# A change to a kernel

A Trainium2 kernel in raw Bass. Each change is traced through the code before it is run; then its result is given, and at the end why.

## The inputs

From the reference program:

~~~python
kernel_name = 'mk_gps_d2_gnn_r16_cf0e25'
~~~

The reference program's inputs, by name, type and shape:

~~~text
x: float32 [3125, 256]
src: int32 [100000]
dst: int32 [100000]
edge_weight: float32 [100000]
L0_gnn_eps: float32 [1]
L0_gnn_W1: float32 [256, 512]
L0_gnn_b1: float32 [512]
L0_gnn_W2: float32 [512, 256]
L0_gnn_b2: float32 [256]
L0_gnn_gamma: float32 [256]
L0_gnn_beta: float32 [256]
L0_mix_t: float32 [4]
L0_mix_w_qkv: float32 [256, 384]
L0_mix_mem_kv: float32 [2, 4, 32, 4]
L0_mix_w_out: float32 [128, 256]
L0_mix_b_out: float32 [256]
L0_mix_g_out: float32 [256]
L0_mix_g_pre: float32 [256]
L0_ffn_Wg: float32 [8, 256]
L0_ffn_bg: float32 [8]
L0_ffn_W1: float32 [8, 1024, 256]
L0_ffn_b1: float32 [8, 1024]
L0_ffn_W2: float32 [8, 256, 1024]
L0_ffn_b2: float32 [8, 256]
L1_gnn_W1: float32 [256, 256]
L1_gnn_b1: float32 [256]
L1_gnn_W2: float32 [256, 256]
L1_gnn_b2: float32 [256]
L1_mix_w_qkv: float32 [1536, 256]
L1_mix_w_out: float32 [256, 512]
L1_mix_b_out: float32 [256]
L1_ffn_Wr: float32 [256, 8]
L1_ffn_W1s: float32 [256, 1024]
L1_ffn_b1s: float32 [1024]
L1_ffn_W2s: float32 [1024, 256]
L1_ffn_b2s: float32 [256]
L1_ffn_W1p: float32 [8, 256, 1024]
L1_ffn_b1p: float32 [8, 1024]
L1_ffn_W2p: float32 [8, 1024, 256]
L1_ffn_b2p: float32 [8, 256]
~~~

## The kernel

This version passes the check below. Parts that the changes do not touch are left out, as marked.

~~~python
from contextlib import ExitStack
import concourse.bass as bass
from concourse import mybir
F32 = mybir.dt.float32
I32 = mybir.dt.int32
BF16 = mybir.dt.bfloat16
F32R = mybir.dt.float32r
ALU = mybir.AluOpType
ACT = mybir.ActivationFunctionType
AX = mybir.AxisListType.X
AXY = mybir.AxisListType.XY
N = 3125
D = 256
T = 25
G = 7
NP = T * 128
LAST = N - (T - 1) * 128
# ... lines 18 to 22 left out
WG = 13
FIRSTS = 784
WN = WG * 128
# ... lines 26 to 29 left out
SURE = 2 * N // 256 + 1
# ... lines 31 to 48 left out
    def add(self, ins):
        self.n += 1
        ins.then_inc(self.sem, 1)
# ... lines 52 to 54 left out
def program(nc, ctx, a, out):
    at, sems = {}, {}
    def S(name):
        if name not in sems:
            sems[name] = ctx.enter_context(nc.semaphore(name))
        return sems[name]
# ... lines 61 to 73 left out
    X = sb("X", [128, T, D])
# ... lines 75 to 85 left out
    CB = sb("CB", [128, 128 * 4 + 8 + 1 + 32 + WG + 128 + T + 2])
# ... lines 87 to 89 left out
    w2h = CB[:, 553:553 + WG]
    iota = CB[:, 553 + WG:681 + WG]
    number = CB[:, 681 + WG:681 + WG + T]
    none = [CB[:, 681 + WG + T + q:682 + WG + T + q] for q in range(2)]
# ... lines 94 to 107 left out
    gprec, gb1, gb2, epsc, scalec = cols[:, 10:12], cols[:, 12:14], cols[:, 14:16], cols[:, 16:17], cols[:, 17:18]
    rows = sb("rows", [128, 3 * D + 8])
    bout0, gout0, bout1 = rows[:, 0:D], rows[:, D:2 * D], rows[:, 2 * D:3 * D]
    bg = rows[:, 3 * D:3 * D + 8]
    small = sb("small", [128, 1000])
    memk = small[:, 900:904]
    memkT = sb("memkT", [4, 128])
    memvT = sb("memvT", [4, 129])
    flagi = sb("flagi", [1, 1], I32)
    yob = [sb(f"yo{i}", [128, 2, D]) for i in range(2)]
    tei = sb("tei", [1, NSLOT], I32)
    filled = sb("filled", [1, 2 * NSLOT], I32)
    slot_i = sb("slot_i", [128, 2 * NSLOT], I32)
    slot_p = sb("slot_p", [128, 2 * NSLOT])
    slot_q = sb("slot_q", [128, 2 * NSLOT], I32)
    bankt = [ctx.enter_context(nc.psum_tensor(f"bank{i}", [128, 512], F32)) for i in range(8)]
    B = [b[:, :] for b in bankt]
    h_all = H[:, :, :].rearrange("p c n -> p (c n)")
    x_all = X[:, :, :].rearrange("p t d -> p (t d)")
    r1_all = R1[:, :, :].rearrange("p a n -> p (a n)")
    sc_all = SC[:, :, :].rearrange("p a n -> p (a n)")
    wide_wb = nc.alloc_sbuf_tensor_at("wide_wb", [128, 12000], F32, offset=at["WB"])
    firsts = WB[:, 0:784].bitcast(I32)
    firstf = WB[:, 784:1568]
    below = WB[:, 1568:1568 + WG * 392].bitcast(BF16).rearrange("p (g n) -> p g n", g=WG)
    rowi = r1_all[:, 0:WN].bitcast(I32).rearrange("p (g n) -> p g n", g=WG)
    rowf = DR[:, 0:WN].rearrange("p (g n) -> p g n", g=WG)
    edges = h_all[:, 0:3 * WN].rearrange("p (g n k) -> p g n k", g=WG, k=3)
    edges_i = h_all[:, 0:3 * WN].bitcast(I32).rearrange("p (g n k) -> p g n k", g=WG, k=3)
    edst, esrc = edges_i[:, :, :, 0], edges_i[:, :, :, 1]
    wrel, wlo, eew = edges[:, :, :, 0], edges[:, :, :, 1], edges[:, :, :, 2]
    wok, whii = (t.rearrange("p (g n) -> p g n", g=WG) for t in (r1_all[:, 0:WN], wide_wb[:, 8540:8540 + WN]))
    wkey = wok
    wprod = [wide_wb[:, i:i + 128] for i in range(2944, 2944 + 2 * WN, 128)]
    pick = small[:, 0:92]
    cnt4, row4, beg4 = (pick[:, i * WG:(i + 1) * WG] for i in range(3))
    row4i, beg4i = (pick[:, i * WG:(i + 1) * WG].bitcast(I32) for i in (3, 4))
    inside, goodc, middle = pick[:, 65:66], pick[:, 66:67], pick[:, 67:68]
    ALL_INSIDE = float(2 * EDGES - 128 * WN)
    deg2 = small[:, 970:970 + 2 * WG].rearrange("p (g r) -> p g r", r=2)
    def keys(t, o):
        return t[:, o:o + WINDOWS].bitcast(BF16).rearrange("p (w two) -> p w two", two=2)
    lo2, key2 = keys(DR, 1600), keys(DR, 0)
    PARTS = 3
    parts2 = [t[:, o:o + PARTS * n].bitcast(BF16).rearrange("p (w k two) -> p w k two", k=PARTS, two=2)
              for t, o, n in ((WB, 6400, 512), (r1_all, 2528, 512), (r1_all, 0, 512), (r1_all, 1536, WINDOWS - 1536))]
    left = [WB[:, 6400 + WINDOWS:6400 + WINDOWS + 512], h_all[:, 3 * WN:3 * WN + 512],
            WB[:, 6400 + WINDOWS:6400 + WINDOWS + 512], r1_all[:, 1853:2365]]
    iota16 = r1_all[:, 1764:1828].bitcast(BF16)
    slot16 = r1_all[:, 1828:1853].bitcast(BF16)
    zero = wa[:, :]
    def loads_act(e):
        e.dma_start(CB[:, :], a["consts"]).then_inc(S("consts"), 16)
        e.dma_start(firsts, a["first"].partition_broadcast(128)).then_inc(S("first"), 16)
# ... lines 162 to 169 stand in the diff
        e.dma_start(wo0, a["m_wout"]).then_inc(S("w_in"), 16)
        e.dma_start(bout0, a["m_bout"].partition_broadcast(128)).then_inc(S("w_in"), 16)
        e.dma_start(gout0, a["m_gout"].partition_broadcast(128)).then_inc(S("w_in"), 16)
        e.dma_start(memk, a["m_mk"]).then_inc(S("w_in"), 16)
# ... lines 174 to 179 stand in the diff
        e.dma_start(w2, a["g_w2"].rearrange("(c p) n -> p c n", p=128)).then_inc(S("w_late"), 16)
        e.dma_start(wg[0][:, :, :], a["f0_wg"].rearrange("p (c n) -> p c n", c=2)).then_inc(S("w_late"), 16)
        e.dma_start(wg[1][:, :, :], a["f1_wg"].rearrange("p (c n) -> p c n", c=2)).then_inc(S("w_late"), 16)
        e.dma_start(gc[0][:, :, :], a["c_w1"].rearrange("(c p) n -> p c n", p=128)).then_inc(S("w_late"), 16)
        e.dma_start(gc[1][:, :, :], a["c_w2"].rearrange("(c p) n -> p c n", p=128)).then_inc(S("w_late"), 16)
        e.dma_start(bout1, a["l_bout"].partition_broadcast(128)).then_inc(S("w_late"), 16)
        e.dma_start(bg, a["f0_bg"].partition_broadcast(128)).then_inc(S("w_late"), 16)
    PADS = [d[NP + 128 * q:NP + 128 * (q + 1), :] for d in (XD, Y, out) for q in range(2)]
    UNCOVERED = NP - 8 * OCTETS
    NF = len(PADS) + 1
    BACK = [0, 2, 4, 9, 17, T]
    def back_of(g):
        return slice(BACK[g], BACK[g + 1])
    def out_landed(i):
        return 16 * ((i % 4 == 0) + i // 4 + 1)
    def zero_sp(e):
        e.wait_ge(S("set"), 2)
        for view in PADS:
            e.dma_start(view, zero[:, 0:D]).then_inc(S("fill"), 16)
        e.dma_start(AW[:, 8 * OCTETS:NP].rearrange("(h p) d -> p h d", p=128),
                    zero[:, 0:T * UNCOVERED].rearrange("p (h d) -> p h d", d=UNCOVERED)).then_inc(S("fill"), 16)
    def sets_dve(e, c):
        e.memset(X[:, T - 1, :], 0.0).then_inc(S("set"), 1)
        e.memset(zero, 0.0).then_inc(S("set"), 1)
        e.memset(memvT[:, 128:129], 1.0).then_inc(S("set"), 1)
        e.memset(ones[:, :], 1.0).then_inc(S("set"), 1)
        c.add(e.memset(middle, -1.5))
        e.wait_ge(S("consts"), 16)
        c.add(e.tensor_copy(iota16, iota))
        c.add(e.tensor_scalar(slot16, iota[:, 0:2 * T], 1.0, None, ALU.add))
    COUNTED = 7
    def windows_dve(e, c):
        e.wait_ge(S("first"), 16)
        e.tensor_copy(firstf, firsts).then_inc(S("set"), 1)
        e.wait_ge(S("set"), 5)
        for g in range(COUNTED):
# ... lines 216 to 222 stand in the diff
        c.wait()
        e.tensor_copy(row4i, row4).then_inc(S("rows"), 1)
    def windows_act(e):
        e.wait_ge(S("consts"), 16)
        e.wait_ge(S("set"), 5)
        for g in range(COUNTED, WG):
            e.activation(below[:, g, :], firstf, ACT.Sign, scale=-1.0, bias=w2h[:, g:g + 1],
                         accum_out=cnt4[:, g:g + 1]).then_inc(S("mix0_act"), 1)
    def begins_dve(e, c):
        e.wait_ge(S("drow"), 16 * WG)
        for g in range(WG):
            c.add(e.tensor_scalar(rowf[:, g, :], rowi[:, g, :], w2h[:, g:g + 1], None, ALU.is_lt, ALU.add, accum_out=beg4[:, g:g + 1]))
        c.wait()
        c.add(e.scalar_tensor_tensor(beg4, row4, 128.0, beg4, ALU.mult, ALU.add))
        c.wait()
        e.tensor_copy(beg4i, beg4).then_inc(S("rows"), 1)
    def windows_pool(e):
        e.wait_ge(S("rows"), 1)
        for g in range(WG):
# ... lines 242 to 247 stand in the diff
    def weights_dve(e):
        for g in range(WG):
            for r in range(2):
                e.scalar_tensor_tensor(wprod[2 * g + r], wrel[:, g, :], r + 1.0, eew[:, g, :], ALU.is_equal, ALU.mult,
                                       accum_out=deg2[:, g, r:r + 1]).then_inc(S("fold"), 1)
    def degrees_pool(e):
        e.wait_ge(S("fold"), 2 * WG)
        e.wait_ge(S("good"), 1)
        e.tensor_scalar(deg2, deg2, goodc, None, ALU.mult).then_inc(S("degrees"), 1)
        e.wait_ge(S("degrees"), 1)
        e.dma_start(DEG.rearrange("(g p r) -> p g r", g=WG, r=2), deg2).then_inc(S("deg_out"), 16)
    def place_dve(e, g):
        return e.tensor_scalar(wrel[:, g, :], edst[:, g, :], w2h[:, g:g + 1], -0.5, ALU.subtract, ALU.subtract)
    def places_dve(e, c):
        e.wait_ge(S("edges"), 16 * WG)
        for g in range(WG - 1):
            c.add(place_dve(e, g))
        c.wait()
        place_dve(e, WG - 1).then_inc(S("mix0_dve"), 1)
    def places_act(e):
        e.wait_ge(S("mix0_dve"), M0V_REL + 1)
        e.activation(wok, wrel, ACT.Square, bias=middle).then_inc(S("mix0_act"), 1)
# ... lines 270 to 277 stand in the diff
        e.wait_ge(S("wkey"), 1)
        c.add(e.scalar_tensor_tensor(whii, whii.bitcast(I32), 2.0, wrel, ALU.mult, ALU.add))
    def keys_dve(e, c):
        c.wait()
        e.wait_ge(S("inside"), 1)
        e.scalar_tensor_tensor(wkey, wok, 0.25, whii, ALU.is_le, ALU.mult).then_inc(S("wkey"), 1)
    FILLS = 4
    def windows_of(f):
        return slice(512 * f, min(512 * f + 512, WINDOWS))
    def twice(v):
        return v.unsqueeze(2).to_broadcast([128, v.shape[1], 2])
    def fill_of(f):
        o = windows_of(f)
        return B[4 + f][:, 0:o.stop - o.start]
    def part_of(f):
        o = windows_of(f)
        return B[6 + f % 2][:, 0:o.stop - o.start]
    def turn_keys_pe(e, v, f, bank):
        for g in range(4 * f, min(4 * f + 4, WG)):
            m = e.transpose(B[bank][:, (g - 4 * f) * 128:(g - 4 * f + 1) * 128], v[:, g, :], ident)
        return m
    def places_pe(e):
        e.wait_ge(S("wkey"), 1)
        for f in range(FILLS):
            turn_keys_pe(e, wlo, f, 4 + f).then_inc(S("keyT"), 1)
    def keys_pe(e):
        e.wait_ge(S("wkey"), 2)
        for f in range(FILLS):
            e.wait_ge(S("lo16"), f + 1)
            turn_keys_pe(e, wkey, f, 4 + f).then_inc(S("keyT"), 1)
    def total_pe(e):
        e.wait_ge(S("set"), 4)
        e.wait_ge(S("inside"), 1)
        e.matmul(B[3][:, 0:1], ones[:, :], inside, start=True, stop=True).then_inc(S("total"), 1)
    def good_dve(e):
        e.wait_ge(S("total"), 1)
        e.tensor_scalar(goodc, B[3][:, 0:1], ALL_INSIDE, None, ALU.is_equal).then_inc(S("good"), 1)
        e.tensor_scalar(flagi[0:1, 0:1], B[3][0:1, 0:1], ALL_INSIDE, None, ALU.is_equal).then_inc(S("good"), 1)
    def keys_act(e):
        for f in range(FILLS):
            e.wait_ge(S("keyT"), f + 1)
            e.copy(lo2[:, windows_of(f), :], twice(fill_of(f))).then_inc(S("lo16"), 1)
    def keys16_act(e):
        e.wait_ge(S("good"), 1)
        for f in range(FILLS):
            e.wait_ge(S("keyT"), FILLS + f + 1)
            e.activation(key2[:, windows_of(f), :], twice(fill_of(f)), ACT.Copy, scale=goodc).then_inc(S("key16"), 1)
    def turn_weights_pe(e, f):
        if f == 0:
            e.wait_ge(S("edges"), 16 * WG)
        if f < 2:
            e.wait_ge(S("key16"), f + 3)
        else:
            e.wait_ge(S("key16"), dve_step(f - 2, 0))
        turn_keys_pe(e, eew, f, 6 + f % 2).then_inc(S("keyT"), 1)
# ... lines 333 to 371 left out
    def add_dve(e, k, p):
        t0, n = pair(p)
        e.wait_ge(S("addT"), PAIRS * (k // 2) + p + 1)
        e.tensor_tensor(X[:, t0:t0 + n, :], X[:, t0:t0 + n, :],
# ... lines 376 to 379 left out
    def statistics_dve(e, k, g, ready):
        ts = tiles_of(g)
        n = normed(k, g) - 1 - 2 * len(ts)
        for t in ts:
            ready(t)
            e.bn_stats(st6[:, t, :], X[:, t, :]).then_inc(S("norm"), 1)
# ... lines 386 to 404 left out
    def norm_act(e, k, spare=None):
        for g in range(G):
# ... lines 407 to 411 left out
            for t in ts:
                e.activation(XN[:, t, :], X[:, t, :], ACT.Identity, scale=rstd[:, t:t + 1],
# ... lines 414 to 464 left out
            if ready is None:
                warm_pe(e, 7, 6)
            if ready is not None and g >= 2:
                scores_pe(e, k, g - 2)
        turn_pe(e, k, G - 1)
        if ready is not None:
            scores_pe(e, k, G - 2)
            scores_pe(e, k, G - 1)
    def x_added(e, k):
        def ready(t):
            if t == 0 and k == 1:
                e.wait_ge(S("x_re"), 80)
            if t % 2 == 0:
                add_dve(e, k, t // 2)
        return ready
    def x_back(e):
        def ready(t):
            if t in BACK:
                e.wait_ge(S(f"sp{BACK.index(t)}"), 16)
        return ready
    class Group:
        def __init__(self, wide, base, space, n):
            self.wide, self.base, self.space, self.n = wide, base, space, n
        def rows_of_blocks(self, k):
            o = self.base + k * self.space
            return self.wide[:, o:o + (128 + k) * self.n].rearrange("p (t c) -> p t c", c=128 + k)
        def q(self):
            return self.rows_of_blocks(0)
        def k(self, n):
            return self.rows_of_blocks(1)[:, 0:n, 0:128]
        def one(self):
            return self.rows_of_blocks(2)[:, :, 128:129]
        def tile(self, i, k):
            o = self.base + k * self.space + (128 + k) * i
            return self.wide[:, o:o + 128 + (k == 2)]
        def qkv(self, i):
            o, s = self.base + 128 * i, self.space + i
            return self.wide[:, o:o + 3 * s].rearrange("p (k c) -> p k c", c=s)[:, :, 0:128]
    wide_r1 = nc.alloc_sbuf_tensor_at("wide_r1", [128, 4096], F32, offset=at["R1"])
    sections = [Group(wide_wb, 0, 2838, 22), Group(wide_r1, 2048, 388, 3)]
    QT = [sections[t // 22].tile(t % 22, 0) for t in range(T)]
    KT = [sections[t // 22].tile(t % 22, 1) for t in range(T)]
    VT = [sections[t // 22].tile(t % 22, 2) for t in range(T)]
    groups = [(sections[0].q()[:, 0:11, :], sections[0].k(22)[:, 0:11, :], 0, 11),
              (sections[0].q()[:, 11:22, :], sections[0].k(22)[:, 11:22, :], 11, 11),
              (sections[1].q(), sections[1].k(3), 22, 3)]
    sd = small[:, 300:350].rearrange("p (k t) -> p k t", k=2)
    rs = small[:, 832:857]
    grow = small[:, 325:350]
    qm, qd = small[:, 375:475], small[:, 475:575]
    km, kb, kmore = small[:, 575:703], small[:, 704:832], small[:, 100:228]
    k2 = small[:, 904:906]
    s2, r2 = small[:, 906:931], small[:, 931:956]
    cwo = yob[1][:, 0, :]
    qt = [SC[:, i, :] for i in range(2)]
# ... lines 520 to 528 stand in the diff
    def full_of(t0, n):
        return n if t0 + n < T else n - 1
    def qk_bank(t):
        return B[4 + t % 4]
    def out_bank(t):
        return B[2 + 2 * (t // 4 % 2) + t % 4 // 2]
    def out_of(t):
        return out_bank(t)[:, t % 2 * D:(t % 2 + 1) * D]
    def tiles_evacuated(g):
        return range(4 * (g - 2), T if g == G - 1 else 4 * (g - 1)) if g >= 2 else range(0)
    def first_norm_dve(e, c):
        for g in range(G):
            ts, i = tiles_of(g), g + 1
            o = slice(ts[0], ts[-1] + 1)
            if g == 0:
                e.wait_ge(S("x_in0"), 16)
                e.wait_ge(S("set"), 4)
            if g == 3:
                e.wait_ge(S("x_in1"), 32)
            statistics_dve(e, 0, g, lambda t: None)
            c.add(e.tensor_scalar(sd[:, 1, o], mv[:, o, 1], 1.0, None, ALU.mult))
            c.wait()
            e.tensor_scalar(sd[:, 0, o], mv[:, o, 1], 1.0, 1e-5, ALU.mult, ALU.add).then_inc(S("var"), 1)
            if g == 4:
                begins_dve(e, c)
            if g == 0:
                e.wait_ge(S("w_in"), W_IN)
                for k in range(2):
                    e.tensor_scalar(gw[:, k, :], gw[:, k, :], gprec[:, k:k + 1], None, ALU.mult).then_inc(S("mix0_dve"), 1)
            e.wait_ge(S("std"), i)
            e.reciprocal(rstd[:, o], rstd[:, o]).then_inc(S("norm"), 1)
            e.wait_ge(S("norm"), normed(0, g))
            e.scalar_tensor_tensor(nbias[:, o], mv[:, o, 0], -1.0, rstd[:, o], ALU.mult, ALU.mult).then_inc(S("nb"), 1)
            if g in LENGTHS:
                lengths_dve(e, c, LENGTHS[g])
            if g:
                turn_dve(e, 0, g - 1)
        q_sub_dve(e, c, 0)
        k_max_dve(e, c, 0)
        turn_dve(e, 0, G - 1)
        e.tensor_scalar(grow, rstd, 1.0, None, ALU.add).then_inc(S("mix0_dve"), 1)
        for section in sections:
            c.add(e.memset(section.one(), 1.0))
    def lengths_dve(e, c, o):
        c.add(e.tensor_scalar(rs[:, o], sd[:, 1, o], 1e-30, None, ALU.max))
        c.wait()
        c.add(e.reciprocal(rs[:, o], rs[:, o]))
        c.wait()
        c.add(e.tensor_tensor(rs[:, o], rs[:, o], mv[:, o, 1], ALU.mult))
        c.wait()
        c.add(e.tensor_tensor(rs[:, o], rs[:, o], sd[:, 1, o], ALU.add))
        c.wait()
        c.add(e.tensor_tensor(rs[:, o], rs[:, o], rstd[:, o], ALU.mult))
        c.wait()
        c.add(e.tensor_scalar(rs[:, o], rs[:, o], 0.5, 1e-12 / 16, ALU.mult, ALU.max))
        c.wait()
        e.reciprocal(rs[:, o], rs[:, o]).then_inc(S("mix0_dve"), 1)
    def first_norm_act(e):
        for g in range(G):
            ts, i = tiles_of(g), g + 1
            o = slice(ts[0], ts[-1] + 1)
            e.wait_ge(S("var"), i)
            e.sqrt(sd[:, :, o], sd[:, :, o]).then_inc(S("std"), 1)
            e.wait_ge(S("nb"), i)
            for t in ts:
                e.activation(XN[:, t, :], X[:, t, :], ACT.Identity, scale=rstd[:, t:t + 1],
                             bias=nbias[:, t:t + 1]).then_inc(S("xn"), 1)
            if g:
                turn_act(e, 0, g - 1)
            for t in tiles_evacuated(g):
                if t == 4 * (G - 2):
                    turn_act(e, 0, G - 1)
                first_products_act(e, t)
    def first_products_act(e, t):
        e.wait_ge(S("mix0_dve"), M0V_RS + (t >= 12) + (t >= 20) + 1)
        e.wait_ge(S("qk"), t + 1)
        e.activation(sections[t // 22].qkv(t % 22), qk_bank(t)[:, 0:384].rearrange("p (k c) -> p k c", k=3), ACT.Copy,
                     scale=rs[:, t:t + 1]).then_inc(S("qkv"), 1)
    def first_norm_pe(e):
        for g in range(G):
            turn_pe(e, 0, g)
            if g:
                first_products_pe(e, g - 1)
        first_products_pe(e, G - 1)
    def first_products_pe(e, g):
        if g == 0:
            e.wait_ge(S("mix0_dve"), M0V_W + 2)
        e.wait_ge(S("xt0"), g + 1)
        e.wait_ge(S("xt1"), g + 1)
        for t in tiles_of(g):
            if t >= 4:
                e.wait_ge(S("qkv"), t - 3)
            e.matmul(qk_bank(t)[:, 0:384], XT[:, 0, t * 128:(t + 1) * 128], gw[:, 0, :], start=True, stop=False)
            e.matmul(qk_bank(t)[:, 0:384], XT[:, 1, t * 128:(t + 1) * 128], gw[:, 1, :], start=False, stop=True).then_inc(S("qk"), 1)
    def mix0_pe(e):
        e.wait_ge(S("mix0_dve"), M0V_KMAX + 1)
        e.transpose(B[0][:, 0:128], km, ident).then_inc(S("mix0_pe"), 1)
# ... lines 626 to 632 stand in the diff
        for t in range(T):
# ... lines 634 to 644 stand in the diff
                if j == 1:
                    e.wait_ge(S("mix0_dve"), M0V_CWO + 1)
                if j >= 2:
                    e.wait_ge(S("qt"), j - 1)
                for k, t in enumerate(tiles_of(j)):
                    m = e.transpose(B[j % 2][:, k * 128:(k + 1) * 128], QT[t], ident)
                m.then_inc(S("qT"), 1)
            if j:
                outs_pe(e, j - 1)
            if j == 1:
                keys_pe(e)
            if j in TURNED:
                turn_weights_pe(e, TURNED.index(j))
    TURNED = (1, 2, 5, 6)
    def outs_pe(e, j):
        e.wait_ge(S("qt"), j + 1)
        if j == 1:
            e.wait_ge(S("key16"), 2)
        for k, t in enumerate(tiles_of(j)):
            if t % 2 == 0 and t >= 8:
                e.wait_ge(S("xmix"), t // 2 - 3)
            e.matmul(out_of(t), qt[j % 2][:, k * 128:(k + 1) * 128], cwo, start=(k % 2 == 0), stop=True,
                     skip_group_check=True).then_inc(S("ot"), 1)
    def q_exp_act(e, i):
        q = groups[i][0]
        e.wait_ge(S("qsub"), i + 1)
        e.activation(q, q, ACT.Exp).then_inc(S("qexp"), 1)
    def x_sum_act(e, tiles):
        for t in tiles:
            e.activation(X[:, t, :], X[:, t, :], ACT.Identity, scale=grow[:, t:t + 1], bias=nbias[:, t:t + 1]).then_inc(S("xsum"), 1)
# ... lines 675 to 681 stand in the diff
        for i, (_, k, t0, n) in enumerate(groups):
            e.wait_ge(S("mix0_dve"), M0V_KSUB + i + 1)
            k = k[:, 0:full_of(t0, n), :]
            e.activation(k, k, ACT.Exp).then_inc(S("mix0_act"), 1)
        e.wait_ge(S("mix0_dve"), M0V_KSUB + 4)
        e.activation(KT[T - 1][0:LAST, 0:128], KT[T - 1][0:LAST, 0:128], ACT.Exp).then_inc(S("mix0_act"), 1)
# ... lines 688 to 693 stand in the diff
                n = len(tiles_of(j)) * 128
                e.wait_ge(S("qT"), j + 1)
                if j >= 2:
                    e.wait_ge(S("ot"), 4 * (j - 1))
                e.copy(qt[j % 2][:, 0:n], B[j % 2][:, 0:n]).then_inc(S("qt"), 1)
            if j == 0:
                continue
            ts = tiles_of(j - 1)
            for t in ts:
                e.wait_ge(S("ot"), min(t // 2 * 2 + 2, T))
                if t >= 4:
                    e.wait_ge(S("sq"), t - 3)
                e.activation(junk[t % 4], out_of(t), ACT.Square, accum_out=s2[:, t:t + 1]).then_inc(S("sq"), 1)
            e.wait_ge(S("sq"), ts[-1] + 1)
            o = slice(ts[0], ts[-1] + 1)
            e.sqrt(r2[:, o], s2[:, o]).then_inc(S("root2"), 1)
            if j == 1:
                keys16_act(e)
            if j in (1, 2):
                highs_act(e, j - 1)
            if j in (2, 3):
                mids_act(e, j - 2)
            if j in (4, 5):
                lows_act(e, j - 4)
    def q_sub_dve(e, c, i):
        q, _, t0, n = groups[i]
        gq = q.rearrange("p t (h d) -> p t h d", d=32)
        m4 = qm[:, t0 * 4:(t0 + n) * 4].rearrange("p (t h) -> p t h", h=4)
        e.wait_ge(S("qkv"), t0 + n)
        c.add(e.tensor_reduce(m4, gq, AX, ALU.max))
        c.wait()
        e.tensor_tensor(gq, gq, m4.unsqueeze(3).to_broadcast([128, n, 4, 32]), ALU.subtract).then_inc(S("qsub"), 1)
    def q_norm_dve(e, c, i):
        q, _, t0, n = groups[i]
        gq = q.rearrange("p t (h d) -> p t h d", d=32)
        d4 = qd[:, t0 * 4:(t0 + n) * 4].rearrange("p (t h) -> p t h", h=4)
        e.wait_ge(S("qexp"), i + 1)
        c.add(e.tensor_reduce(d4, gq, AX, ALU.add))
        c.wait()
        c.add(e.reciprocal(d4, d4))
        c.wait()
        e.tensor_tensor(gq, gq, d4.unsqueeze(3).to_broadcast([128, n, 4, 32]), ALU.mult).then_inc(S("qn"), 1)
    def k_max_dve(e, c, i):
        _, k, t0, n = groups[i]
        to = kmore if i else km
        e.wait_ge(S("qkv"), t0 + n)
        c.wait()
        c.add(e.tensor_reduce(to, k[:, 0:full_of(t0, n), :].rearrange("p t c -> p c t"), AX, ALU.max))
        if i:
# ... lines 743 to 749 stand in the diff
        c.wait()
        e.tensor_tensor(km[0:LAST, :], km[0:LAST, :], KT[T - 1][0:LAST, 0:128], ALU.max).then_inc(S("mix0_dve"), 1)
        c.add(e.tensor_reduce(k2[:, 1:2], memk, AX, ALU.max))
        e.wait_ge(S("mix0_pe"), M0P_KMAX + 1)
        c.add(e.tensor_reduce(k2[:, 0:1], B[0][:, 0:128], AX, ALU.max))
        c.wait()
        c.add(e.tensor_tensor(k2[:, 0:1], k2[:, 0:1], k2[:, 1:2], ALU.max))
        c.wait()
        e.tensor_scalar(km, ident, k2[:, 0:1], None, ALU.mult).then_inc(S("mix0_dve"), 1)
        c.add(e.tensor_scalar(bout0, bout0, 0.25, None, ALU.mult))
        q_sub_dve(e, c, 2)
        e.wait_ge(S("mix0_pe"), M0P_KALL + 1)
        c.add(e.tensor_copy(kb, B[1][:, 0:128]))
        c.wait()
        for _, k, t0, n in groups:
            full = full_of(t0, n)
            e.tensor_tensor(k[:, 0:full, :], k[:, 0:full, :],
# ... lines 767 to 787 stand in the diff
            o = slice(ts[0], ts[-1] + 1)
            e.wait_ge(S("root2"), j + 1)
            c.add(e.tensor_scalar(r2[:, o], r2[:, o], 1.0 / 16, 1e-12 / 16, ALU.mult, ALU.max))
            c.wait()
            c.add(e.reciprocal(r2[:, o], r2[:, o]))
            for t0 in ts[::2]:
                n = min(2, T - t0)
                c.wait()
                for t in range(t0, t0 + n):
                    c.add(e.scalar_tensor_tensor(out_of(t), out_of(t), r2[:, t:t + 1], gout0, ALU.mult, ALU.mult))
                c.wait()
                e.wait_ge(S("xsum"), t0 + n)
                e.tensor_tensor(X[:, t0:t0 + n, :], X[:, t0:t0 + n, :],
                                out_bank(t0)[:, 0:n * D].rearrange("p (t d) -> p t d", d=D), ALU.add).then_inc(S("xmix"), 1)
            if j in (0, 1):
                first_rest_dve(e, j)
            if j in (2, 3):
                second_rest_dve(e, j - 2)
            if j == 4:
                hots_dve(e, 0)
    dcol = small[:, 860:885]
    dmask = small[:, 770:795]
    bst = small[:, 600:756].rearrange("p (c k s) -> p c k s", c=2, s=6)
    bmv = small[:, 96:100].rearrange("p (c k) -> p c k", k=2)
    bsc = small[:, 956:964].rearrange("p (c k) -> p c k", k=4)
    CNT = [WBr[:, i * NP:(i + 1) * NP].rearrange("p (h d) -> p h d", d=128) for i in range(2)]
    AWB = [x_all[:, i * NP:(i + 1) * NP].rearrange("p (h d) -> p h d", d=128) for i in range(2)]
    xnh, xnl = hr_, XNr
    KEYS = 2 * T
    PAIRED = (T + 1) // 2
    NB = (OCTETS + 1) // 2
    hidden = wb_[:, 1024:2048].rearrange("p (h n) -> p h n", h=4)
    sums = [yob[i][:, 0, :] for i in range(2)]
    hot_lo = [t[:, o:o + 512].bitcast(BF16).rearrange("p (t n) -> p t n", n=128) for t, o in ((sc_all, 1312), (sc_all, 0))]
    hot_key = [t[:, o:o + 800].bitcast(BF16).rearrange("p (t k n) -> p t k n", k=4, n=KEYS) for t, o in ((wb_, 0), (sc_all, 512))]
    def octets(n):
        return range(2 * n, min(2 * n + 2, OCTETS))
    def windows(n):
        return slice(8 * n, min(8 * n + 8, WINDOWS))
    def along(v, o, n):
        return v[:, o, :].unsqueeze(2).to_broadcast([128, o.stop - o.start, n // 2, 2])
    def by_two(v):
        return v.rearrange("p t (n two) -> p t n two", two=2)
    def row(v, o):
        return v.rearrange("p (n two) -> p n two", two=2).unsqueeze(1).to_broadcast([128, o.stop - o.start, v.shape[1] // 2, 2])
    def hots_dve(e, n):
        o, s = windows(n), n % 2
        m = o.stop - o.start
        key = by_two(hot_key[s][:, 0:m, 0, :])
        if n >= 2:
            e.wait_ge(S("win"), 2 * (n - 1))
        if o.start % 512 == 0:
            e.wait_ge(S("lo16"), act_step(o.start // 512, 2))
        e.tensor_tensor(key, row(slot16, o), along(key2, o, KEYS), ALU.is_equal).then_inc(S("key1"), 1)
        e.tensor_tensor(by_two(hot_lo[s][:, 0:m, :]), row(iota16, o), along(lo2, o, 128), ALU.is_equal).then_inc(S("lo1"), 1)
# ... lines 843 to 895 left out
    def reload_sp(e):
        wait_aw(e)
        for g in range(5):
            e.dma_start(X[:, 5 * g:5 * g + 5, :],
# ... lines 900 to 928 left out
    def sums_dve(e, b):
        n = columns_of(b)
        to = XT[:, :, 128 * b:128 * b + n]
        if b == 0:
            e.wait_ge(S("gate"), 1)
            e.wait_ge(S("qk"), T)
# ... lines 935 to 976 left out
    def stats_dve(e, q):
        o = pair_cols(q)
        e.wait_ge(S("lay"), 6 * q + 6)
        for c in range(2):
            e.bn_stats(bst[:, c, q, :], XT[:, c, o.start:min(N, o.stop)]).then_inc(S("bst"), 1)
# ... lines 982 to 1001 left out
    def count_act(e):
        highs_act(e, 2)
        for b in range(T + 6):
            for i in range(8):
                if has_batch(b, i):
                    hots_act(e, 8 * b + i)
                if b == 0 and 1 <= i < 6:
                    if i == 1:
                        e.wait_ge(S("fold"), 2 * WG)
# ... lines 1011 to 1064 left out
    def count_pool(e):
        e.wait_ge(S("good"), 2)
        good = e.value_load(flagi[0:1, 0:1], min_val=0, max_val=1)
# ... lines 1068 to 1070 left out
        with e.Else():
            e.wait_ge(S("xd_out"), 80)
            e.wait_ge(S("qk"), T)
# ... lines 1074 to 1097 left out
    def ends(e, i):
        return (e.value_load(a["src"].unsqueeze(0)[:, bass.ds(i, 1)], min_val=0, max_val=N - 1),
                e.value_load(a["dst"].unsqueeze(0)[:, bass.ds(i, 1)], min_val=0, max_val=N - 1))
# ... lines 1101 to 1167 left out
    class Routing:
        def __init__(self, L):
# ... lines 1170 to 1177 left out
            self.hii = pp[5].bitcast(I32).rearrange("p (k t) -> p k t", k=2)
# ... lines 1179 to 1253 left out
    def route_dve(e, L, c):
# ... lines 1255 to 1335 left out
        ci = e8[5].bitcast(I32)
# ... lines 1337 to 1341 left out
        c.add(e.tensor_scalar(ci, ci, 8, 8, ALU.logical_shift_right, ALU.logical_shift_left))
# ... lines 1343 to 1361 left out
        c.add(e.tensor_scalar(hii, hii, 7, None, ALU.logical_shift_right))
# ... lines 1363 to 1765 left out
    def shared_dve(e, i):
        f, w = NSLOT + i, shared_w(i)
        n = w // 128
        xv = X[:, 2 * i:2 * i + n, :]
# ... lines 1770 to 1776 left out
    def shared_sp(e, i):
# ... lines 1778 to 1781 left out
        e.dma_start(out[256 * i:256 * i + n * 128, :].rearrange("(t p) d -> p t d", p=128),
                    X[:, 2 * i:2 * i + n, :]).then_inc(S(f"sp{4 + i % 4}"), 16)
# ... lines 1784 to 1799 left out
    def fetch_sp(e):
        wait_all_added(e, 0)
        for g in range(len(BACK) - 1):
            o = back_of(g)
            e.dma_start(X[:, o.start:o.stop, :],
# ... lines 1805 to 1866 left out
    def mix1_dve(e, c):
# ... lines 1868 to 1894 left out
        e.scalar_tensor_tensor(bd, dt4, 1.0 / N, mask64.unsqueeze(1).to_broadcast([128, 4, 128]),
# ... lines 1896 to 1908 left out
        for t in range(T):
            e.wait_ge(S("mixed_pe"), MIXP_OUT + t + 1)
            e.tensor_tensor(X[:, t, :], X[:, t, :], out_bank1(t)[:, 0:D], ALU.add).then_inc(S("mixed_dve"), 1)
            e.wait_ge(S("mixed_dve"), MIXV_OUT + 2 * (t + 1) - 1)
            e.tensor_tensor(X[:, t, :], X[:, t, :], bout1, ALU.add).then_inc(S("mixed_dve"), 1)
# ... lines 1914 to 2058 left out
            band, st = divmod(n, T)
            if NW * k + n + PR - 1 < 2 * NW:
                weight_low(e, NW * k + n + PR - 1)
            if st < T - 1:
                continue
            e.wait_ge(S("wmm"), NW * k + n + 1)
            for ch in range(2):
                i = 2 * (PB * k + band) + ch
                o = slice(band * PW, (band + 1) * PW)
                s = cs[i % 2]
                if i >= 2:
                    e.wait_ge(S("conv"), i - 1)
                e.tensor_tensor(s, conv_bank(k, band, ch)[:, 0:PW], DR[:, o], ALU.mult).then_inc(S("cfree"), 1)
                e.wait_ge(S("cfree"), i + 1)
                c.add(e.tensor_scalar(s, s, 0.9, b9[:, k, ch:ch + 1], ALU.mult, ALU.add))
                c.wait()
                e.scalar_tensor_tensor(H[:, ch, o], src[:, ch, o], 0.1, s, ALU.mult, ALU.add).then_inc(S("conv"), 1)
    def conv_bank(k, band, ch):
        return B[2 * ((PB * k + band) % 4) + ch]
    def conv_pe(e, k):
        for band in range(PB):
            if band >= 4:
                e.wait_ge(S("cfree"), 2 * (PB * k + band - 3))
            if k == 0 and band in (0, 1, 3):
                e.wait_ge(S("mixed_dve"), MIXV_OUT + 2 * (T - (2, 3, None, 1)[band] + 1) - 1)
            for st in range(T):
                m = NW * k + band * T + st
                if band == 0:
                    e.wait_ge(S("lows"), T * k + st + 1)
                e.wait_ge(S("wlow"), m + 1)
                ah, al = split_w(m)
                for c in range(2):
                    o = slice(c * 128, (c + 1) * 128)
                    for i, (x, y) in enumerate(((highs, ah), (highs, al), (lows, ah))):
                        mm_ = e.matmul(conv_bank(k, band, c)[:, 0:PW], x[st][:, o], y,
                                       start=(st == 0 and i == 0), stop=(st == T - 1 and i == 2))
                mm_.then_inc(S("wmm"), 1)
    def biases_dve(e, c):
        c.add(e.tensor_scalar(b9[:, 0, :], gb1, 0.9, None, ALU.mult))
        c.add(e.tensor_scalar(b9[:, 1, :], gb2, 0.9, None, ALU.mult))
        c.add(e.memset(H[:, :, PB * PW:NP], 0.0))
        c.wait()
    def h_convolved(e):
        def ready(t0, n):
            e.wait_ge(S("conv"), 2 * PB + convolved_to((t0 + n) * 128))
        return ready
    def x_ready(e, k):
        def ready(t):
            e.wait_ge(S("xadd"), PAIRS * (k // 2) + t // 2 + 1)
        return ready
    def xn_ready(e, k):
        def ready(t):
            e.wait_ge(S("xn"), T * k + t + 1)
        return ready
# ... lines 2113 to 2118 stand in the diff
        for g in range(5):
            e.wait_ge(S("xmix"), (5 * g + 4) // 2 + 1)
            e.dma_start(Y[g * 640:(g + 1) * 640, :].rearrange("(t p) d -> p t d", p=128),
                        X[:, 5 * g:5 * g + 5, :]).then_inc(S(f"x_out{g // 3}"), 16)
        weights_out_sp(e)
        reload_sp(e)
        weights_sp(e)
        store_sp(e, Y, X, "y_out", x_ready(e, 1))
        store_sp(e, XD, XN, "xd_out", xn_ready(e, 1))
        begin_sp(e, 0)
        slots_sp(e, 0)
        fetch_sp(e)
        roots_sp(e)
        e.wait_ge(S("dots"), T)
        conv_sp(e, 0)
        conv_sp(e, 1)
        e.wait_ge(S("wmm"), 2 * NW)
        load_sp(e, 1, 0, SHARED, None)
        load_sp(e, 1, 1, SHARED, None)
        store_sp(e, XD, XN, "xd_out", xn_ready(e, 3))
        between(e, iter(()), lambda i: None, lambda: begin_sp(e, 1), lambda i: shared_sp(e, i))
        slots_sp(e, 1)
        wait_out(e)
        wait_all_added(e, 1)
    def act_program(e):
        def shared_weights_act(g):
            if 1 <= g <= 4:
                parts_act(e, 1, (g - 1) // 2, SHARED, ((g - 1) % 2,))
        loads_act(e)
        windows_act(e)
        first_norm_act(e)
        mix0_act(e)
        count_act(e)
        bn_act(e)
        norm_act(e, 1, lambda g: later_bands_act(e, g))
        finish(route_act(e, 0))
        parts_act(e, 0, 0, 0)
        e.wait_ge(S("slots"), 1)
        e.wait_ge(S("xd_out"), 160)
        slots_act(e, 0)
        key_weights_act(e)
        norm_act(e, 2, lambda g: split_act(e, 0) if g == G - 1 else None)
        mix1_act(e)
        project_act(e, 0)
        conv_act(e, 0)
        project_act(e, 1)
        conv_act(e, 1)
        norm_act(e, 3, shared_weights_act)
        def begin():
            e.wait_ge(S("slots"), 3)
            parts_act(e, 1, 0, use_of(1, 0))
        steps = route_act(e, 1)
        next(steps)
        next(steps)
# ... lines 2173 to 2266 left out
def _layout(i):
# ... lines 2268 to 2281 left out
    window = np.arange(WG)[None, :] * 128 + k[:, None]
# ... lines 2283 to 2285 left out
    consts = np.concatenate([
        np.eye(128), k[:, None] < k[None, :], k[:, None] // 32 == k[None, :] // 32, k[:, None] // 64 == k[None, :] // 64,
        np.broadcast_to(np.arange(8), (128, 8)), (k < LAST)[:, None],
        np.broadcast_to(np.arange(NSLOT) * TS, (128, NSLOT)), np.where(window < WINDOWS, 2 * window, -10000) - 0.5,
        np.broadcast_to(k, (128, 128)),
        np.where(np.arange(T) * 128 + k[:, None] < N, np.arange(T) * 128 + k[:, None] + 1, 0), NP + 128 + k[:, None], NP + 256 + k[:, None]], axis=1).astype(np.float32)
    mem = f["L0_mix_mem_kv"].reshape(2, 128, 4)
    return {
        "x": f["x"], "src": src, "dst": dst, "ew": ew, "edges": np.stack([dst, src, ew.view(np.int32)], axis=1).reshape(-1),
# ... lines 2295 to 2312 left out
def kernel(**inputs):
# ... lines 2314 to 2326 left out
    return r.results[0]["out_0"][:N]
~~~

## The check

Each version is built for the chip and then run in the instruction-level simulator with its race detector on. The run must end, and the outputs must be finite and agree with the reference within bounds. A version can fail by a data race, a semaphore race, a deadlock, NaN or inf, wrong values, a read of memory that it has not written, or a refusal by the build. The simulator fills memory that was never written with NaN and refuses most reads of bytes that still belong to an earlier tile.

## Change 1, to the kernel above

~~~diff
--- before.py
+++ after.py
@@ -162,8 +162,6 @@
         for i in range(2):
             e.dma_start(X[:, 12 * i:12 * i + 12, :],
                         a["x"][12 * i * 128:12 * (i + 1) * 128, :].rearrange("(t p) d -> p t d", p=128)).then_inc(S(f"x_in{i}"), 16)
-        e.wait_ge(S("set"), 1)
-        e.dma_start(X[0:LAST, T - 1, :], a["x"][(T - 1) * 128:N, :]).then_inc(S("x_in1"), 16)
     def early_sp(e):
         e.dma_start(gw, a["m_wqkv"].rearrange("(c p) n -> p c n", p=128)).then_inc(S("w_in"), 16)
         e.dma_start(cols[:, 0:16], a["cols"]).then_inc(S("w_in"), 16)
@@ -174,6 +172,8 @@
         e.dma_start(memkT[:, :], a["m_mkT"]).then_inc(S("w_in"), 16)
         e.dma_start(memvT[:, 0:128], a["m_mvT"]).then_inc(S("w_in"), 16)
         e.dma_start(epsc, a["eps"].partition_broadcast(128)).then_inc(S("w_in"), 16)
+        e.wait_ge(S("set"), 1)
+        e.dma_start(X[0:LAST, T - 1, :], a["x"][(T - 1) * 128:N, :]).then_inc(S("x_in1"), 16)
     def late_sp(e):
         e.wait_ge(S("fill"), 16 * NF)
         e.dma_start(w1, a["g_w1"].rearrange("(c p) n -> p c n", p=128)).then_inc(S("w_late"), 16)
@@ -216,7 +216,7 @@
             c.add(e.tensor_scalar(below[:, g, :], firstf, w2h[:, g:g + 1], None, ALU.is_lt, ALU.add, accum_out=cnt4[:, g:g + 1]))
         c.wait()
         c.add(e.tensor_scalar(row4[:, 0:COUNTED], cnt4[:, 0:COUNTED], 1.0, 0.0, ALU.subtract, ALU.max))
-        e.wait_ge(S("mix0_act"), M0A_PLACES)
+        e.wait_ge(S("mix0_act"), M0A_KEXP)
         c.add(e.tensor_scalar(row4[:, COUNTED:WG], cnt4[:, COUNTED:WG], 0.5, FIRSTS / 2 - 1, ALU.mult, ALU.add))
         c.wait()
         c.add(e.tensor_scalar(row4[:, COUNTED:WG], row4[:, COUNTED:WG], 0.0, None, ALU.max))
@@ -242,6 +242,7 @@
             e.indirect_dma_start(rowi[:, g, :], None, a["dst"].rearrange("(r k) -> r k", k=128),
                                  bass.IndirectOffsetOnAxis(ap=row4i[:, g:g + 1], axis=0)).then_inc(S("drow"), 16)
         e.wait_ge(S("rows"), 2)
+        e.wait_ge(S("qk"), T)
         for g in range(WG):
             e.indirect_dma_start(h_all[:, 384 * g:384 * (g + 1)].bitcast(I32), None, a["edges"].rearrange("(r k) -> r k", k=3),
                                  bass.IndirectOffsetOnAxis(ap=beg4i[:, g:g + 1], axis=0)).then_inc(S("edges"), 16)
@@ -270,8 +271,9 @@
         e.wait_ge(S("mix0_act"), M0A_PLACES + 1)
         e.activation(sc_all[:, 0:WN], r1_all[:, 0:WN], ACT.Sign, scale=-1.0, bias=ones[:, 0:1],
                      accum_out=inside).then_inc(S("inside"), 1)
+    def shift_dve(e, c):
+        c.add(e.tensor_scalar(whii.bitcast(I32), esrc, 7, None, ALU.logical_shift_right))
     def places_in_tiles_dve(e, c):
-        c.add(e.tensor_scalar(whii.bitcast(I32), esrc, 7, None, ALU.logical_shift_right))
         c.wait()
         e.scalar_tensor_tensor(wlo, whii.bitcast(I32), -128.0, esrc, ALU.mult, ALU.add).then_inc(S("wkey"), 1)
     def tiles_dve(e, c):
@@ -520,9 +522,9 @@
     junk = [yob[0][:, 0, :], yob[0][:, 1, :], yob[1][:, 1, :], SC[:, 2, 0:D]]
     LENGTHS = {2: slice(0, 12), 4: slice(12, 20), 6: slice(20, T)}
     M0P_KMAX, M0P_KALL, M0P_CTX, M0P_MASKED, M0P_CWO = range(5)
-    M0A_PLACES, M0A_KEXP, M0A_MEM = WG - COUNTED, WG - COUNTED + 1, WG - COUNTED + 5
-    M0V_W, M0V_RS, M0V_GROW, M0V_REL, M0V_KMAX, M0V_DIAG, M0V_KSUB, M0V_MEM, M0V_MASKED, M0V_CTX, M0V_CWO = (
-        0, 2, 5, 6, 7, 8, 9, 13, 14, 15, 16)
+    M0A_KEXP, M0A_MEM, M0A_PLACES = WG - COUNTED, WG - COUNTED + 4, WG - COUNTED + 5
+    M0V_W, M0V_RS, M0V_GROW, M0V_KMAX, M0V_DIAG, M0V_KSUB, M0V_MEM, M0V_REL, M0V_MASKED, M0V_CTX, M0V_CWO = (
+        0, 2, 5, 6, 7, 8, 12, 13, 14, 15, 16)
     HEAD_SCALE = 32 ** -0.5
     def rows_of(t):
         return 128 if t < T - 1 else LAST
@@ -626,7 +628,6 @@
         e.wait_ge(S("mix0_dve"), M0V_DIAG + 1)
         e.matmul(B[1][:, 0:128], ones[:, :], km, start=True, stop=True).then_inc(S("mix0_pe"), 1)
         warm_pe(e, 2, 24)
-        total_pe(e)
         e.wait_ge(S("mix0_act"), M0A_MEM + 1)
         e.wait_ge(S("mix0_act"), M0A_KEXP + 4)
         e.matmul(B[2][:, 0:129], memkT[:, :], memvT[:, :], start=True, stop=False)
@@ -634,11 +635,12 @@
             r = rows_of(t)
             m = e.matmul(B[2][:, 0:129], KT[t][0:r, 0:128], VT[t][0:r, 0:129], start=False, stop=(t == T - 1))
         m.then_inc(S("mix0_pe"), 1)
-        places_pe(e)
         e.wait_ge(S("mix0_dve"), M0V_MASKED + 1)
         e.transpose(B[0][:, 0:128], km, ident).then_inc(S("mix0_pe"), 1)
         e.wait_ge(S("mix0_dve"), M0V_CTX + 1)
         e.matmul(B[1][:, 0:D], kb, wo0, start=True, stop=True).then_inc(S("mix0_pe"), 1)
+        places_pe(e)
+        total_pe(e)
         for j in range(G + 1):
             if j < G:
                 e.wait_ge(S("qn"), tiles_of(j)[-1] // 11 + 1)
@@ -675,7 +677,6 @@
     def mix0_act(e):
         e.wait_ge(S("mix0_dve"), M0V_GROW + 1)
         q_exp_act(e, 0)
-        places_act(e)
         q_exp_act(e, 1)
         x_sum_act(e, range(0, 8))
         q_exp_act(e, 2)
@@ -688,6 +689,7 @@
         e.wait_ge(S("mix0_dve"), M0V_MEM + 1)
         e.activation(memkT[:, :], memkT[:, :], ACT.Exp).then_inc(S("mix0_act"), 1)
         x_sum_act(e, range(8, T))
+        places_act(e)
         keys_act(e)
         for j in range(G + 1):
             if j < G:
@@ -743,7 +745,6 @@
             c.wait()
             c.add(e.tensor_tensor(km, km, kmore, ALU.max))
     def mix0_dve(e, c):
-        places_dve(e, c)
         q_sub_dve(e, c, 1)
         k_max_dve(e, c, 1)
         k_max_dve(e, c, 2)
@@ -767,21 +768,22 @@
                             kb.unsqueeze(1).to_broadcast([128, full, 128]), ALU.subtract).then_inc(S("mix0_dve"), 1)
         e.tensor_tensor(KT[T - 1][0:LAST, 0:128], KT[T - 1][0:LAST, 0:128], kb[0:LAST, :], ALU.subtract).then_inc(S("mix0_dve"), 1)
         e.tensor_tensor(memkT[:, :], memkT[:, :], kb[0:4, :], ALU.subtract).then_inc(S("mix0_dve"), 1)
-        q_norm_dve(e, c, 0)
-        places_in_tiles_dve(e, c)
-        good_dve(e)
+        for i in range(3):
+            q_norm_dve(e, c, i)
+        places_dve(e, c)
         e.wait_ge(S("mix0_pe"), M0P_CTX + 1)
         c.add(e.reciprocal(k2[:, 1:2], B[2][:, 128:129]))
         c.wait()
         e.scalar_tensor_tensor(km, B[2][:, 0:128], k2[:, 1:2], mask32, ALU.mult, ALU.mult).then_inc(S("mix0_dve"), 1)
-        tiles_dve(e, c)
+        shift_dve(e, c)
         e.wait_ge(S("mix0_pe"), M0P_MASKED + 1)
         e.tensor_copy(kb, B[0][:, 0:128]).then_inc(S("mix0_dve"), 1)
-        keys_dve(e, c)
+        places_in_tiles_dve(e, c)
+        tiles_dve(e, c)
+        good_dve(e)
         e.wait_ge(S("mix0_pe"), M0P_CWO + 1)
         e.scalar_tensor_tensor(cwo, B[1][:, 0:D], HEAD_SCALE, bout0, ALU.mult, ALU.add).then_inc(S("mix0_dve"), 1)
-        q_norm_dve(e, c, 1)
-        q_norm_dve(e, c, 2)
+        keys_dve(e, c)
         weights_dve(e)
         for j in range(G):
             ts = tiles_of(j)
@@ -2113,6 +2115,7 @@
     def sp_program(e):
         early_sp(e)
         e.wait_ge(S("qk"), T)
+        e.wait_ge(S("edges"), 16 * WG)
         store_sp(e, XD, XN, "xd_out", xn_ready(e, 0))
         zero_sp(e)
         late_sp(e)
~~~

### Trace

1. The diff in order:
 - `loads_act`/`early_sp`: the load of tile 24 of X, with its `set` wait, moves from ACT to SP; it touches `x_in1`.
 - `windows_dve`: the wait constant changes name.
 - `windows_pool`: `qk >= T` is added before the edges gathers into `h_all`.
 - `shift_dve` is split from `places_in_tiles_dve`; it touches `whii` and `esrc`.
 - The M0A and M0V numbers are permuted.
 - PE: `total_pe` (bank 3) and `places_pe` (banks 4 to 7) move behind the CWO matmul.
 - ACT: `places_act` moves behind `x_sum_act(8..T)`.
 - DVE: `places_dve` follows all three `q_norm_dve`; shift, places, tiles, good and keys are re-slotted.
 - SP: `edges` is waited before the XD store.

2. Tile 24 load. DVE issues `e.memset(X[:, T - 1, :], 0.0).then_inc(S("set"), 1)` as its first `set` increment, and SP waits for 1 before the DMA. Does the count of `x_in1` survive? ACT's i=1 load gives 16 and SP's gives 16. DVE waits for `x_in1` 32 at g==3, before tile 24 is reached, and 32 needs both DMAs in full. The `w_in` DMAs are issued ahead of the new wait, so `W_IN` is not held by it. ACT lost a `set >= 1` wait, but `windows_act` has `set` 5, and ACT's X reads wait on `nb`, which DVE raises after its own load waits. Closed.

3. `mix0_act` values. `windows_act` covers g=7..12, six increments. K exp then gives 7, 8, 9 for the groups and 10 for the last tile; memkT gives 11, Square 12. The constants are KEXP=6, MEM=10, PLACES=11. `windows_dve` waits for 6, as before, since old PLACES was 6. PE waits for MEM+1=11 and KEXP+4=10. Sign waits for 12, its own Square. All agree.

4. `mix0_dve` values. gw gives 1, 2; lengths 3, 4, 5; grow 6. In `mix0_dve`, the km max gives 7 (KMAX=6) and the diagonal 8 (DIAG=7). K subtraction gives 9, 10, 11 and the last tile 12 (KSUB=8), memkT 13 (MEM=12), the last place 14 (REL=13), masked km 15, kb 16, cwo 17. Each matches its constant plus one. ACT's K exps wait for 9, 10, 11, then 12; memkT exp waits for 13; `places_act` waits for 14.

5. Can the new waits close a cycle? Pool waits for `rows` 2, raised by `begins_dve` at g==4, which needs only `drow`; those gathers come before the new wait. `qk` reaches 25 on PE from the transposes, gw and ACT's evacuation, none of which needs edges. Edges then land, and `places_dve` passes. SP's wait for edges needs only Pool, and its `early_sp` loads are already issued. No cycle.

6. DVE's q norms wait for `qexp` 1, 2, 3. ACT runs q exp 2 before K exp, and its `qsub` 3 comes from `q_sub_dve(e, c, 2)` ahead of the K subtraction. PE's context chain needs values 11 and 10 of `mix0_act`, which ACT reaches before `places_act`. DVE then gets CTX, writes masked km (15), shifts, gets MASKED, and copies kb (16). PE meets CTX+1=16, runs CWO, then waits for `wkey` 1. DVE raises that from `places_in_tiles_dve` without waiting for CWO. PE next waits for `inside` 1; ACT gives it after value 14 of `mix0_dve`, with no wait on a later PE step. `total` then frees `good_dve`. DVE's CWO wait is already met, and `keys_dve` needs `inside`. Then j=0 needs `qn` 1 and j=1 needs value 17. ACT's `keys_act` needs `keyT` 1..4 from `places_pe`. The chain ends.

7. Is `wrel` complete when `tiles_dve` reads it? The last `place_dve` increments `mix0_dve`, not c. The Trainium skill says the DRAIN does not make a same-engine read-after-write safe. In the old order the later PE handshakes covered it. Now PE's MASKED transpose waits for 15, counted past REL's 14, and DVE waits `M0P_MASKED + 1` before `places_in_tiles_dve` and `tiles_dve`. The read is ordered. `shift_dve` sits before that wait, but it reads only `esrc`, column 1, written by the DMA already waited for; place writes column 0.

8. Split shift. `whii` is written under `c.add`, and `places_in_tiles_dve` begins with `c.wait()`, so the shifted values are there. `wlo` over `esrc` is elementwise in place, and the shift's read of `esrc` is finished by the same wait. `tiles_dve` rewrites `whii` after `wkey` 1, which covers the read of `whii`. `keys_dve` does `c.wait()` and waits for `inside`, so ACT's Square and Sign over `wok` are finished before `wkey` overwrites it.

9. Overlap in wide_wb. Section 0 has n=22: q is 0..2816, k 2838..5676, v 5676..8536. `whii` starts at 8540, so the shift touches no Q, K or V. `wprod` covers 2944..6272, over K and V. PE's reads of both end with CTX, waited for long before `weights_dve`. `wok` is R1 0..1664, while section 1 starts at 2048. Its old contents, `rowi`, were consumed in `begins_dve`, whose `c.wait()` precedes rows 2 and hence the edges. Closed.

10. SC: Sign writes `sc_all[:, 0:WN]`, which covers `qt` and `junk[3]`. It is now much nearer to ACT's first `qt` copy. Is the copy ordered behind it? The copy waits for `qT` 1; PE increments that after `total_pe`, which waited for `inside` 1, Sign's own increment. The chain orders it.

11. PSUM. `total_pe` writes bank 3; DVE's two good reads come before cwo. PE first reuses bank 3 in `outs_pe(0)`, at j=1, after `mix0_dve` 17. The DVE queue is strict FIFO by the skill, and the reads precede the cwo instruction. The `places_pe` banks 4 to 7 last held QKV products; DVE's `q_sub_dve(2)` waited for all 25 `qkv` before it could raise `wkey`. Keys reuse each bank after `lo16` f+1. Bank 1 holds CWO's output until value 17, awaited before the j=1 transposes. Bank 0's readers end at 16, awaited before CWO and so before j=0.

12. `goodc` is written by `good_dve` before any reader: ACT waits for `good` 1 in `keys16_act`, Pool likewise, and the flag load waits for `good` 2. No added operand changes type or memory; the shift instruction is the old one under a new name. The definitions of `H`, `wa` and the later waits on `fill` are left out; SP keeps its issue order and only gains a wait there.

13. Weighing. Every renumbered wait agrees with the new issue order, the wait graph ends, and the shifted buffers keep their orderings. The riskiest new access is `tiles_dve` reading `wrel` so soon after `places_dve`. It is closed by `e.wait_ge(S("mix0_pe"), M0P_MASKED + 1)`, together with PE's wait for `M0V_MASKED + 1`. Second is the `qt` copy over Sign's output, closed by PE's `inside` wait. The forecast is that the version passes; what remains is in the lines left out.

Verdict before the run: it passes the check (chance of passing: 88 in 100).

### Result

The version passed the check. It also gave the right result on a Trainium2 chip.

## Why change 1 passed

A near version failed with a data race:

~~~text
PsumBankConflict: PSUM bank conflict (core 0): PE WRITE(bank3) and the earlier DVE READ(bank3) both use PSUM bank 3, partitions 0-31, and nothing orders them: the earlier instruction is DVE instruction #200 and engine PE is only synchronized with DVE instructions through #196.
Prior Instruction I-13254 : DVE TensorScalarPtr out=[dt.int32@flagi_set:[[1, 1], [1, 1]]] in=[dt.float32@bank3_set:[[512, 1], [1, 1]], -12992] op0=AluOpType.is_equal reverse0=False op1=AluOpType.bypass reverse1=False apply_transpose=False is_tensor_scalar_addr=False is_scalar_tensor_tensor=False is_tensor_tensor_scan=False negate_second_output=False  update:S[good]++1
[cut]
~~~

From that version to this one:

~~~diff
--- before.py
+++ after.py
@@ -780,9 +780,9 @@
         e.tensor_copy(kb, B[0][:, 0:128]).then_inc(S("mix0_dve"), 1)
         places_in_tiles_dve(e, c)
+        tiles_dve(e, c)
+        good_dve(e)
         e.wait_ge(S("mix0_pe"), M0P_CWO + 1)
         e.scalar_tensor_tensor(cwo, B[1][:, 0:D], HEAD_SCALE, bout0, ALU.mult, ALU.add).then_inc(S("mix0_dve"), 1)
-        tiles_dve(e, c)
         keys_dve(e, c)
-        good_dve(e)
         weights_dve(e)
         for j in range(G):
~~~

The easiest break was PSUM bank 3. `total_pe` writes it and `good_dve` reads it twice, last into `flagi`. PE next writes it in `outs_pe(e, 0)`: `out_bank` gives bank 3 for tiles 2 and 3. No wait there names `good`. PE's cover is `e.wait_ge(S("mix0_dve"), M0V_CWO + 1)` at j == 1, value 17, which the `cwo` instruction raises. That covers only DVE instructions issued up to `cwo`. Here `good_dve(e)` stands before `cwo`, so both reads are covered.

The near version issued `cwo`, then `tiles_dve`, `keys_dve` and `good_dve`. Its message pairs PE's write of bank 3 with the read into `flagi`, DVE #200, while PE is synchronized only through #196. Four compute instructions follow `cwo` in that order (tiles, keys, `goodc`, `flagi`), so #196 is likely `cwo`. The PE write is not named by id; it is likely the tile 2 matmul of `outs_pe(e, 0)`.

The rule is in the PSUM page: two engines on one bank and quadrant must be kept apart by a semaphore. The message shows how far the `cwo` increment reaches. The kernel before the change also has `good_dve` ahead of `cwo`. The near version on a chip was not run.

The trace in hindsight. The forecast was right. Step 11 decided it: "DVE's two good reads come before cwo", with PE's first reuse after `mix0_dve` 17. That is exactly the order that the near version lacked. Step 13 ranked the `wrel` read as riskiest; the near run points at bank 3 instead. The recounts hold: `mix0_act` 6 to 12, `mix0_dve` 1 to 17, section 0 ending at 8536, `wprod` 2944 to 6272. Step 10 used the shape of SC, which is left out. The simulator pass settles the doubts on cycles and ordering in its model, and the chip run gave the right result.

To carry over. When PSUM readers move among a queue's instructions, find the increment that the bank's next reader or writer on another engine waits for, and check that it is on a compute instruction or a drain and that every reader is issued no later than the instruction that raises it.
